# A change to a kernel

A Trainium2 kernel in Tile. Each change is traced through the code before it is run; then its result is given, and at the end why.

## The inputs

From the reference program:

~~~python
kernel_name = 'mk_decoder_preln_d1_seqx_r8_5a46d4'
~~~

The reference program's inputs, by name, type and shape:

~~~text
x: float32 [32, 128, 128]
ctx_1024: float32 [32, 128, 128]
L0_attn_W_attn: float32 [384, 128]
L0_attn_b_attn: float32 [384]
L0_attn_W_proj: float32 [128, 128]
L0_attn_b_proj: float32 [128]
L0_xattn_Wk: float32 [128, 128]
L0_xattn_Wv: float32 [128, 128]
L0_xattn_bv: float32 [128]
L0_xattn_Wq: float32 [128, 128]
L0_xattn_bq: float32 [128]
L0_xattn_Wo: float32 [128, 128]
L0_xattn_bo: float32 [128]
L0_ffn_router_w: float32 [8, 128]
L0_ffn_w_gate: float32 [8, 128, 256]
L0_ffn_w_up: float32 [8, 128, 256]
L0_ffn_w_down: float32 [8, 256, 128]
L0_ffn_sw_gate: float32 [128, 256]
L0_ffn_sw_up: float32 [128, 256]
L0_ffn_sw_down: float32 [256, 128]
L0_ffn_gate_w: float32 [1, 128]
~~~

## The kernel

This version passes the check below. Parts that the changes do not touch are left out, as marked.

~~~python
from contextlib import ExitStack
import concourse.bass as bass
import concourse.tile as tile
from concourse import mybir
from concourse.masks import make_identity
from concourse._compat import with_exitstack
FP = mybir.dt.float32
AF = mybir.ActivationFunctionType
ALU = mybir.AluOpType
AX = mybir.AxisListType
P = 128
NB = 4
NH = 16
HD = 8
NE = 8
FF = 256
EPS = 1e-5
TOP = 2
CAP = 30 * 128
GROUPS = ((0, 7), (7, 8))
STAGES = {1: 8, 2: 8, 3: 8, 4: 8, 5: 8, 6: 24, 7: 16}
MOST = 24
# ... lines 23 to 28 stand in the diff
WID = 320
S_BUFS = 3
SHARED = tuple(8 * c + 28 for c in range(8))
EXPERTS = {c: (8 * c + 21, 1.0) for c in range(1, 6)}
EXPERTS[6], EXPERTS[7] = (68, 0.5), (80, 0.5)
DENSE = 3
MIXED = 0,2
NORMS = {"a": 0, "x": 2, "f": 2}
URGE = 1
class Plan:
    LATE = {"pe": 0.3, "dve": 0.15, "act": 0.25, "pool": 0.2, "sp": 2.0}
    def __init__(self):
        self.items = []
        self.writers, self.readers = {}, {}
        self.before = {}
        self.pools = {}
        self.t = {}
    def own(self, key, tile_):
# ... lines 47 to 49 left out
    def add(self, engine, cost, rank, fn, r=(), w=(), late=None, claims=()):
        n = len(self.items)
        after = set()
        for key in r:
            after.update(self.writers.get(key, ()))
        for key in w:
            after.update(self.readers.get(key, ()))
        for key in w:
            if key in r or self.readers.get(key):
                self.before[key] = self.writers.get(key, []) + self.readers.get(key, [])
                self.writers[key] = []
                self.readers[key] = []
            after.update(self.before.get(key, ()))
            self.writers.setdefault(key, []).append(n)
        for key in r:
            if key not in w:
                self.readers.setdefault(key, []).append(n)
        late = self.LATE[engine] if late is None else late
        keys = tuple(sorted(set(r) | set(w) | set(claims), key=str))
        place, rank = rank if isinstance(rank, tuple) else (rank, rank)
        self.items.append((engine, cost, rank, fn, after, keys, late, place))
    def emit(self, look=0.25, ahead=12):
# ... lines 72 to 81 left out
        at = [0.0] * len(items)
# ... lines 83 to 89 left out
        out, behind = set(), 0
        while ready:
            best = {}
            while by_rank[behind] in out:
                behind += 1
            until = items[by_rank[behind]][7] + ahead
            for n in ready:
                engine, cost, rank, fn, after, keys, late, place = items[n]
                t = max(at[n], free.get(engine, 0.0))
                ok = place <= until
# ... lines 100 to 109 left out
                if ok:
                    best.setdefault(engine, []).append((t, rank, n))
            assert best, ("no item can begin", sorted((items[n][2], items[n][5]) for n in ready))
            picks = []
            for engine, c in best.items():
                first = min(c)[0]
                t, rank, n = min(
                    (x for x in c if x[0] <= first + look), key=lambda x: (x[1], x[2])
# ... lines 118 to 129 left out
            end = t + cost
            free[engine] = end
            done = end + late
# ... lines 133 to 137 left out
            for m in then[n]:
                at[m] = max(at[m], done)
# ... lines 140 to 146 left out
def kernel_body(
    ctx: ExitStack,
    tc: tile.TileContext,
    x: bass.AP,
    ctxT: bass.AP,
    wqkvT: bass.AP,
    b_attn: bass.AP,
    wprojT: bass.AP,
    b_proj: bass.AP,
    wk: bass.AP,
    wv: bass.AP,
    bv: bass.AP,
    wq: bass.AP,
    bq: bass.AP,
    woT: bass.AP,
    bo: bass.AP,
    rwT: bass.AP,
    w_all: bass.AP,
    w_down: bass.AP,
    sw_gate: bass.AP,
    sw_up: bass.AP,
    sw_down: bass.AP,
    rope_q: bass.AP,
    rope_k: bass.AP,
    perm: bass.AP,
    causal: bass.AP,
    rank: bass.AP,
    part: bass.AP,
    tri: bass.AP,
    ids: bass.AP,
# ... lines 177 to 182 stand in the diff
    nc = tc.nc
    B = x.shape[0]
    NCH = B // NB
    TC = NB * P
    PSUM = bass.MemoryType.PSUM
    const = ctx.enter_context(tc.tile_pool(name="const", bufs=1))
    keep = ctx.enter_context(tc.tile_pool(name="keep", bufs=1))
    xs = []
    for c in range(NCH):
        xs.append(keep.tile([P, NB, P], FP, tag=f"x{c}", name=f"x{c}"))
    gate_all = keep.tile([P, NCH, NB], FP, tag="gate", name="gate_all")
    def load_chunk(c, engine=nc.sync, lo=0, hi=NB):
        engine.dma_start(
            out=xs[c][:, lo:hi], in_=x[c * NB + lo : c * NB + hi].rearrange("b t d -> t b d")
        )
    def load(shape, src, name, engine=None, dtype=FP):
        t = const.tile(shape, dtype, tag=name, name=name)
        (engine or nc.sync).dma_start(out=t, in_=src)
        return t
    plan = Plan()
    T = plan.t
    I32 = mybir.dt.int32
    U32 = mybir.dt.uint32
    def due(rank, name, shape, src, dtype=FP):
        t = const.tile(shape, dtype, tag=name, name=name)
        plan.own(name, t)
        plan.add("sp", 0.4, rank, lambda: nc.sync.dma_start(out=t, in_=src), w=[name])
        return t
# ... lines 211 to 215 left out
    rq_sb = load([P, 4, 4, QB], rope_q, "ropeq", nc.scalar)
    causal_sb = load([P, QB], causal, "causal", nc.scalar)
    for c in range(NCH):
        plan.own(("x", c), xs[c])
        if c:
            plan.add("sp", 0.4, 8 * c - 14, lambda c=c: load_chunk(c), w=[("x", c)])
    perm_sb = due(-7, "perm", [P, P], perm)
    wproj_sb = due(-7, "wproj", [P, P], wprojT)
    bproj_sb = due(-7, "bproj", [P, P], b_proj.partition_broadcast(P))
    wk_sb = due(-6, "wk", [P, P], wk)
    wq_sb = due(-6, "wq", [P, P], wq)
    bq_col = due(-6, "bqcol", [P, 1], bq.rearrange("(p o) -> p o", o=1))
    wv_sb = due(-5, "wv", [P, P], wv)
    wo_sb = due(-5, "wo", [P, P], woT)
    bvx_col = due(-5, "bvxcol", [P, 1], bv.rearrange("(p o) -> p o", o=1))
    bo_sb = due(-5, "bo", [P, P], bo.partition_broadcast(P))
    rw_sb = due(-1, "rw", [P, NE + 1], rwT)
    rank_sb = due(-1, "rank", [P, NE], rank.partition_broadcast(P))
# ... lines 234 to 239 stand in the diff
    wgu_sb = const.tile([P, 1, 2, FF], FP, tag="wgu", name="wgu_sb")
    wd_sb = const.tile([P, NE + 1, 2, P], FP, tag="wd", name="wd_sb")
    plan.own("sw", wgu_sb)
    plan.own("ew", wgu_sb)
    def load_shared():
        nc.sync.dma_start(out=wgu_sb[:, 0, 0, :], in_=sw_gate)
        nc.sync.dma_start(out=wgu_sb[:, 0, 1, :], in_=sw_up)
        nc.sync.dma_start(
            out=wd_sb[:, NE], in_=sw_down.rearrange("(k p) d -> p k d", p=P)
        )
    plan.add("sp", 1.2, 4, load_shared, w=["sw"])
    def load_experts():
        nc.sync.dma_start(
            out=wd_sb[:, :NE], in_=w_down.rearrange("e (k p) d -> p e k d", p=P)
        )
    plan.add("sp", 1.2, 14, load_experts, w=["ew"])
    dram = ctx.enter_context(tc.tile_pool(name="dram", bufs=1, space=bass.MemoryType.DRAM))
    rows_d, res_d = [], []
    for f in range(len(GROUPS)):
        rows_d.append(
            dram.tile([NE * CAP + P, ROW], FP, tag=f"rows{f}", name=f"rows_d{f}")
        )
        res_d.append(dram.tile([NOWHERE, P], FP, tag=f"res{f}", name=f"res_d{f}"))
        plan.own(("rows", f), rows_d[f])
# ... lines 264 to 272 left out
    nc.scalar.activation(warm, warm, AF.Exp)
# ... lines 274 to 283 left out
    for n in range(3):
        prs.append(keep.tile([P, 2, WID], FP, tag=f"pr{n}", name=f"pr{n}"))
    rank_b = rank_sb.unsqueeze(1).to_broadcast([P, NB, NE])
    def rows(t):
        return t.unsqueeze(1).to_broadcast([P, NB, P])
# ... lines 289 to 304 left out
    for n in range(3):
        plan.own(("pr", n), prs[n])
    def tiles(pool, tag, bufs, shape, home=None):
        home = home or tag
        def of(*at):
            key = (tag, *at)
# ... lines 311 to 316 left out
        return of
# ... lines 318 to 325 left out
    k_pm = tiles(ps_m, "pm", 8 - 2 * S_BUFS, [P, TC])
# ... lines 327 to 341 left out
    k_vo = tiles(wp, "vo", 2, [P, NB, P])
# ... lines 343 to 350 left out
    def rows4(t):
        return t if len(t.shape) == 3 else t.rearrange("p (b k) -> p b k", b=NB)
# ... lines 353 to 356 left out
    def folded(col, col_key, w_key, b_key, nm, rank):
        t, pm = held([P, P], f"bias_{nm}"), k_pm("fold", nm)
        plan.add(
            "pe", 0.4, rank,
            lambda: nc.tensor.matmul(
                T[pm][:, 0:P], col.to_broadcast([P, P]), T[w_key], start=True, stop=True
            ),
            r=[*col_key, w_key], w=[pm],
        )
        plan.add(
            "dve", 0.25, rank,
            lambda: nc.vector.tensor_tensor(t, T[pm][:, 0:P], T[b_key], ALU.add),
            r=[pm, b_key], w=[f"bias_{nm}"],
# ... lines 370 to 372 left out
    box_sb = folded(bvx_col, ["bvxcol"], "wo", "bo", "o", 1)
    wqk_sb, wvo_sb = held([P, P], "wqk"), held([P, P], "wvo")
    bqk_col = held([P, 1], "bqk")
    SCALE = float(P) ** -0.5
# ... lines 377 to 380 left out
    def scaled_q():
        nc.vector.tensor_scalar(wqk_sb, T[pm_q][:, 0:P], SCALE, None, ALU.mult)
        nc.vector.tensor_scalar(bqk_col, T[pm_q][:, P : P + 1], SCALE, None, ALU.mult)
# ... lines 384 to 394 left out
    def layernorm(nm, c, rank, xn=None, at=None):
# ... lines 396 to 398 left out
        at = at or (lambda: T[xn])
        def stats():
            for i in range(NB):
                nc.vector.bn_stats(T[st][:, i, :], xs[c][:, i, :])
# ... lines 403 to 407 left out
        def shift():
            nc.vector.scalar_tensor_tensor(
                T[mr], T[mv][:, :, 0], -1.0, T[rs], ALU.mult, ALU.mult
            )
        def scaled():
            for i in range(m):
                nc.scalar.activation(
                    at()[:, i, :], xs[c][:, i, :], AF.Identity,
                    bias=T[mr][:, i : i + 1], scale=T[rs][:, i : i + 1],
                )
        def wide(t):
            return t.unsqueeze(2).to_broadcast([P, NB - m, P])
        def centred():
            nc.gpsimd.tensor_tensor(
                at()[:, m:], xs[c][:, m:], wide(T[mv][:, m:, 0]), ALU.subtract
            )
        def stretched():
            nc.gpsimd.tensor_tensor(at()[:, m:], at()[:, m:], wide(T[rs][:, m:]), ALU.mult)
# ... lines 426 to 435 left out
    def transposed(src, dst, nm, c, rank, at=None):
        pm = k_pm(nm, c)
        at = at or (lambda: T[src])
        def turn():
            for i in range(NB):
                nc.tensor.transpose(T[pm][:, i * P : (i + 1) * P], at()[:, i, :], ident)
        plan.add("pe", 0.66, rank, turn, r=[src], w=[pm], claims=[dst])
        plan.add("act", 0.62, rank, lambda: nc.scalar.copy(T[dst], T[pm]), r=[pm], w=[dst])
    def product(lhsT, rhs, nm, c, rank, *dst, also=()):
        pm = k_pm(nm, c)
        plan.add(
            "pe", 1.1, rank,
            lambda: nc.tensor.matmul(T[pm], lhsT, T[rhs], start=True, stop=True),
            r=[rhs, *also], w=[pm], claims=dst,
        )
        return pm
    def tokens(lhsT, rhs, nm, c, rank, *dst, also=()):
        pm = k_pm(nm, c)
        def go():
            for i in range(NB):
                t = slice(i * P, (i + 1) * P)
                nc.tensor.matmul(T[pm][:, t], T[lhsT][:, t], rhs, start=True, stop=True)
        plan.add("pe", 1.1, rank, go, r=[lhsT, *also], w=[pm], claims=dst)
        return pm
# ... lines 460 to 465 left out
    def first_part(part, lo, hi, rank, xn, xnT, qT):
        n, nm = hi - lo, f"a{part}"
        st, mv, rs, mr = k_st(nm), k_mv(nm), k_rs(nm), k_mr(nm)
        def stats():
            for i in range(n):
                nc.vector.bn_stats(T[st][:, i, :], xs[0][:, lo + i, :])
# ... lines 472 to 476 left out
        def shift():
            nc.vector.scalar_tensor_tensor(
                T[mr][:, 0:n], T[mv][:, 0:n, 0], -1.0, T[rs][:, 0:n], ALU.mult, ALU.mult
            )
        def scaled():
            for i in range(n):
                nc.scalar.activation(
                    T[xn][:, i, :], xs[0][:, lo + i, :], AF.Identity,
                    bias=T[mr][:, i : i + 1], scale=T[rs][:, i : i + 1],
                )
        plan.add("dve", 0.06 + 0.34 * n, rank, stats, r=[("x0", part)], w=[st, mv])
        plan.add("pool", 1.27, rank, root, r=[mv], w=[rs])
        plan.add("dve", 0.18, rank, shift, r=[mv, rs], w=[mr])
        plan.add("act", 0.53 * n, rank, scaled, r=[rs, mr, ("x0", part)], w=[xn, ("xn0", part)])
# ... lines 491 to 503 left out
        def spread():
            for g in range(4):
                t = slice(QB * g, QB * g + QB)
                nc.vector.scalar_tensor_tensor(
                    T["kz", 0][t, g, lo * P : hi * P].rearrange("p (b t) -> p b t", b=n),
                    T[pk][t, 0 : n * P].rearrange("p (b t) -> p b t", b=n), b_col[t, 1:2],
                    rk_sb[t].unsqueeze(1).to_broadcast([QB, n, P]), ALU.add, ALU.mult,
                )
        plan.add("pe", 0.06 + 0.14 * n, rank + 0.1, turn, r=[xn], w=[pt], claims=[xnT])
        plan.add(
            "act", 0.2 + 0.11 * n, rank + 0.1,
            lambda: nc.scalar.copy(T[xnT][:, 0 : n * P], T[pt][:, 0 : n * P]), r=[pt], w=[xnT],
        )
        plan.add("pe", 0.1 + 0.24 * n, rank + 0.2, queries, r=[xnT], w=[pq], claims=[qT])
# ... lines 518 to 526 left out
        plan.add("dve", 0.5 + 0.62 * n, rank + 0.3, spread, r=[pk], w=[("kz", 0), ("kz0", part)])
        return xnT, qT
    def first_qkv(rank):
        plan.own(("kz0", 0), None)
        small = (held3("xn_0", 1, P), held3("xnT_0", P), held3("qT_0", P))
        large = (k_xn("a", 0), k_xnT("a", 0), k_qT(0))
        parts = [
            (0, 1, *first_part(0, 0, 1, rank, *small)),
            (1, NB, *first_part(1, 1, NB, rank + 1, *large)),
        ]
        plan.add(
            "pool", 1.27, rank + 6,
            lambda: nc.gpsimd.tensor_tensor(xs[0], xs[0], rows(bp_sb), ALU.add),
# ... lines 540 to 542 left out
        for b in range(NB):
# ... lines 544 to 546 left out
            def widen(b=b - lo, qe=qe, qT=qT):
                nc.gpsimd.tensor_tensor(
                    T[qe],
                    two(T[qT])[:, b * P : (b + 1) * P]
                    .rearrange("p (i q) -> p i q", i=4).unsqueeze(2)
                    .to_broadcast([P, 4, 4, QB]),
                    rq_sb,
                    ALU.mult,
                )
            plan.add("pool", 1.26, rank + 0.4 + b, widen, r=[qT], w=[qe])
        v, pv = k_v(0), k_pm("v", 0)
        def go():
            for i in range(NB):
                lo, _, xnT, _ = parts[int(i >= 1)]
                nc.tensor.matmul(
                    T[pv][:, i * P : (i + 1) * P], T[xnT][:, (i - lo) * P : (i - lo + 1) * P],
                    wqkv_sb[:, 2 * P : 3 * P], start=True, stop=True,
                )
        plan.add("pe", 1.1, rank + 2.4, go, r=[parts[0][2], parts[1][2]], w=[pv], claims=[v])
        plan.add(
            "act", 0.62, rank + 2.4,
            lambda: nc.scalar.copy(T[v].rearrange("p b g j d -> p (b g j d)"), T[pv]),
            r=[pv], w=[v],
# ... lines 570 to 572 left out
    def placed(c, v, rank):
        vb = ("vbd", c % 2)
        cleared = [("clear", *vb)] if c == 1 else []
        for kb in range(4):
            for j in range(4):
                def place(kb=kb, j=j):
# ... lines 579 to 582 left out
                plan.add("pool", 0.3, rank + 4, place, r=[v, *cleared], w=[vb])
        return vb
    def self_qkv(c, rank):
# ... lines 586 to 588 left out
        plan.add(
            "pool", 1.27, rank + 3,
            lambda: nc.gpsimd.tensor_tensor(xs[c], xs[c], rows(bp_sb), ALU.add),
# ... lines 592 to 605 left out
        for b in range(NB):
            qe = k_qe(c, b)
            qes.append(qe)
            def widen(b=b, qe=qe):
                nc.gpsimd.tensor_tensor(
                    T[qe],
                    T[qT][:, b].rearrange("p (i q) -> p i q", i=4).unsqueeze(2)
                    .to_broadcast([P, 4, 4, QB]),
                    rq_sb,
                    ALU.mult,
# ... lines 616 to 620 left out
        plan.add(
            "dve", 0.8, rank + 2.2,
            lambda: nc.vector.scalar_tensor_tensor(
                T[kT], T[pk].rearrange("p (b t) -> p b t", b=NB), b_col[:, 1:2],
                rows(rk_sb), ALU.add, ALU.mult,
# ... lines 626 to 628 left out
        def spread():
# ... lines 630 to 634 left out
        if True:
            plan.add(
                "sp", 2.0, rank + 2.2, spread,
# ... lines 638 to 641 left out
        pv = tokens(xnT, wqkv_sb[:, 2 * P : 3 * P], "v", c, rank + 2.4, v)
        plan.add(
            "act", 0.62, rank + 2.4,
            lambda: nc.scalar.copy(T[v].rearrange("p b g j d -> p (b g j d)"), T[pv]),
            r=[pv], w=[v],
# ... lines 647 to 649 left out
    def keys(s, i, dense):
        if not dense:
            return T[s][:, :, LAY * i : LAY * i + QB * (i + 1)]
        bank, at = ((0, 160), (1, 128), (1, 32), (0, 0))[i]
        return T[s][:, bank].rearrange("p (g k) -> p g k", g=2)[:, :, at : at + QB * (i + 1)]
    def heads(c, b, h, qkv, n, first):
# ... lines 656 to 658 left out
        s, nm, pr, pT = k_s(n), k_nm(n), ("pr", n % 3), k_pT(n)
# ... lines 660 to 678 left out
        plan.add(
            "pe", 1.4 if kz else 0.95, n - URGE, scores, r=[qe, key], w=[s],
            claims=[nm, den],
        )
        def maxima():
            if kz:
                diag = T[s].rearrange("p u (g i k) -> p (u g) i k", g=2, i=4)[:, :, 1:3, QB:]
                mask = causal_sb.unsqueeze(1).unsqueeze(1).to_broadcast([P, 4, 2, QB])
            else:
                diag = T[s].rearrange("p g (i k) -> p g i k", i=4)[:, :, :, 0:QB]
                mask = causal_sb.unsqueeze(1).unsqueeze(1).to_broadcast([P, 2, 4, QB])
            nc.vector.tensor_tensor(diag, diag, mask, ALU.min)
            for i in range(4):
                nc.vector.tensor_reduce(
                    T[nm][:, :, i], keys(s, i, bool(kz)), AX.X, ALU.max, negate=True
                )
        plan.add("dve", 1.45, n - URGE, maxima, r=[s], w=[s, nm])
        def exponentials():
            for i in range(4):
                for gg in range(2):
                    e = slice(AT[i], AT[i] + QB * (i + 1))
                    nc.scalar.activation(
                        T[pr][:, gg, e], keys(s, i, bool(kz))[:, gg, :], AF.Exp, bias=T[nm][:, gg, i : i + 1],
                        accum_out=T[den][:, b, i, 2 * h + gg : 2 * h + gg + 1],
                    )
        plan.add("act", 2.6, n - URGE, exponentials, r=[s, nm], w=[pr, den])
        plan.add(
            "dve", 0.82, n + 0.5 - URGE,
            lambda: nc.vector.transpose(flat(T[pT]), flat(T[pr])),
            r=[pr], w=[pT],
# ... lines 709 to 712 left out
        pTs = (first, pT)
        def values():
            for kb, lo in ((0, 0), (0, 1), (1, 1), (2, 2), (3, 3)):
                n = 4 - lo if lo else 1
                for g in range(4):
                    a = AT[lo] + QB * kb
                    src = T[pTs[g // 2]][:, g % 2, a : a + QB]
                    if n > 1:
                        src = bass.AP(
# ... lines 722 to 732 left out
        plan.add("pe", 0.9, n + 0.6 - URGE, values, r=[*pTs, vb], w=[y], claims=[yr])
        plan.add(
            "act", 0.3, n + 0.6 - URGE, lambda: nc.scalar.copy(T[yr][:, b, :], T[y][:, 0:P]),
            r=[y], w=[yr],
        )
    def self_out(c, qkv, rank):
# ... lines 739 to 745 left out
        plan.add(
            "pool", 0.6, rank,
            lambda: nc.gpsimd.tensor_copy(
                T[rx], T[rd].unsqueeze(2).to_broadcast([P, NB * NH, HD])
# ... lines 750 to 756 left out
        pr = product(perm_sb, rt, "rd", c, rank, rT, also=["perm"])
        plan.add("act", 0.62, rank, lambda: nc.scalar.copy(T[rT], T[pr]), r=[pr], w=[rT])
        plan.add(
            "pool", 1.27, rank,
            lambda: nc.gpsimd.tensor_tensor(T[yT], flat(T[yr]), T[rT], ALU.mult),
            r=[yr, rT], w=[yT],
        )
        residual(yT, wproj_sb, "o", c, rank, "wproj")
    def residual(lhsT, w, nm, c, rank, key):
        po = tokens(lhsT, w, nm, c, rank, also=[key])
        plan.add(
            "dve", 0.68, rank,
            lambda: nc.vector.tensor_tensor(flat(xs[c]), T[po], flat(xs[c]), ALU.add),
            r=[po, ("x", c)], w=[("x", c)],
        )
    def context(c, rank):
        ct, vo = k_ct(c), k_vo(c)
        plan.add(
            "sp", 0.4, rank,
            lambda: nc.sync.dma_start(out=T[ct], in_=ctxT[:, c * TC : (c + 1) * TC]),
            w=[ct],
# ... lines 778 to 790 stand in the diff
        pq = product(wqk_sb, xnT, "xq", c, rank + 1, xq, also=["wqk"])
        plan.add(
            "act", 0.73, rank + 1,
            lambda: nc.scalar.activation(
                T[xq], T[pq], AF.Identity, bias=bqk_col, scale=1.0
            ),
            r=[pq, "bqk"], w=[xq],
        )
        s, nm, pr, den, rd = k_pm("xs", c), k_xnm(c), k_xpr(c), k_xden(c), k_xrd(c)
        def scores():
            for i in range(NB):
                t = slice(i * P, (i + 1) * P)
                nc.tensor.matmul(T[s][:, t], T[xq][:, t], T[xk][:, t], start=True, stop=True)
        plan.add("pe", 1.1, rank + 2, scores, r=[xq, xk], w=[s], claims=[nm, pr, den])
        plan.add(
            "dve", 0.68, rank + 2,
            lambda: nc.vector.tensor_reduce(T[nm], rows4(T[s]), AX.X, ALU.max, negate=True),
            r=[s], w=[nm],
        )
        def exponentials():
            for i in range(NB):
                nc.scalar.activation(
                    T[pr][:, i, :], T[s][:, i * P : (i + 1) * P], AF.Exp,
                    bias=T[nm][:, i : i + 1], accum_out=T[den][:, i : i + 1],
                )
        plan.add("act", 1.55, rank + 2, exponentials, r=[s, nm], w=[pr, den])
# ... lines 817 to 821 left out
        plan.add(
            "pool", 1.04, rank + 2,
            lambda: nc.gpsimd.tensor_tensor(
                T[pr], T[pr], T[rd].unsqueeze(2).to_broadcast([P, NB, P]), ALU.mult
            ),
            r=[pr, rd], w=[pr],
        )
        transposed(pr, xpT, "tp", c, rank + 3)
# ... lines 830 to 837 left out
        plan.add(
            "dve", 0.68, rank + 3,
            lambda: nc.vector.tensor_tensor(flat(xs[c]), T[pc], flat(xs[c]), ALU.add),
            r=[pc, ("x", c)], w=[("x", c)],
        )
    def once(inst, group):
        tc.declare_no_dep(inst.ins, group=group, reason="distinct rows")
        tc.add_to_no_dep_group(group, inst.ins)
    def scatter(dst, index, src, group, bound):
        once(
            nc.gpsimd.indirect_dma_start(
                out=dst, out_offset=bass.IndirectOffsetOnAxis(ap=index, axis=0),
                in_=src, in_offset=None, bounds_check=bound, oob_is_err=False,
            ),
            group,
        )
    k_xr = tiles(wp, "xr", 2, [P, NB, TOP, ROW])
    k_acc = tiles(sm, "acc", 2, [P, NB + 1, NE])
    all_rows = NE * CAP + P
    def route(c, rank):
        xr = k_xr(c)
        layernorm("f", c, rank, xn=xr, at=lambda: T[xr][:, :, 0, 0:P])
        transposed(
            xr, ("xn3", c), "tf", c, rank + 1, at=lambda: T[xr][:, :, 0, 0:P]
        )
        pm = k_pm("pl", c)
        def small(nm, *shape, dtype=FP):
            key = (nm, c)
            plan.tile(
                key, nm, 2,
# ... lines 868 to 882 stand in the diff
            return t.unsqueeze(1).to_broadcast([P, TOP, NB, NE])
        def logits():
            for i in range(NB):
                nc.tensor.matmul(
                    T[pm][:, i * (NE + 1) : (i + 1) * (NE + 1)],
                    T["xn3", c][:, i * P : (i + 1) * P], rw_sb, start=True, stop=True,
                )
        plan.add("pe", 1.1, rank + 1, logits, r=[("xn3", c), "rw"], w=[pm], claims=[mx, ex])
        def shifted():
# ... lines 892 to 899 stand in the diff
            r=[("gate", c)], w=[("gate", c)],
        )
        plan.add(
            "pool", 0.2, rank + 2.5,
            lambda: nc.gpsimd.tensor_scalar(
                gate_all[:, c, :], gate_all[:, c, :], 1.0, 0.25, ALU.add, ALU.mult
            ),
# ... lines 907 to 937 stand in the diff
        def sums():
# ... lines 939 to 951 stand in the diff
            o = T[pr][:, 0 : NB * NE]
            nc.tensor.matmul(
                o, tri_sb, T[any_].rearrange("p b e -> p (b e)"), start=True, stop=False
            )
            nc.tensor.matmul(
# ... lines 957 to 978 stand in the diff
            r=[("xn", c), xr], w=[("xn", c, 1)],
        )
        plan.add(
            "pool", 0.25, rank + 2,
            lambda: nc.gpsimd.tensor_copy(
                T[xr][:, :, :, ROW - 1].bitcast(I32), ids_sb[:, NB * c : NB * c + NB, :]
            ),
            r=[xr, "ids"], w=[("xn", c, 2)],
        )
        for i in range(NB):
            for k in range(TOP):
                def send(i=i, k=k):
                    scatter(
                        rows_d[half], T[index][:, k, i : i + 1], T[xr][:, i, k, :],
                        f"rows{int(half)}", all_rows - 1,
                    )
                plan.add(
                    "pool", 1.27, rank + 4, send,
                    r=[xr, index, ("xn", c, 1), ("xn", c, 2)], w=[("rows", half)], late=2.2,
                )
        return acc
    def one_tile(nm, f, shape, dtype=FP, bufs=1):
        plan.tile(
            (nm, f), nm, bufs,
            lambda: sm.tile(shape, dtype, tag=nm, name=f"{nm}_{f}", bufs=bufs),
        )
        return (nm, f)
    zero, base = held([P, NE], "zero"), held([P, NE + 1], "base")
    upto = held([P, NE + 1], "upto")
    nc.vector.memset(zero, 0.0)
    nc.vector.memset(base[:, NE : NE + 1], float(CAP * NE))
    nc.vector.memset(upto[:, 0:1], 0.0)
    def tiling(c, f, last, done, rank):
        n, end = STAGES[c], c + 1 == GROUPS[f][1]
        icnt = one_tile("icnt", c, [P, NE], I32)
        full = one_tile("full", c, [P, NE], I32)
        have, cum = one_tile("have", c, [P, NE]), one_tile("cum", c, [P, NE])
        step = one_tile("step", c, [P, NE])
        plan.tile(
            ("tcmp", c), "tcmp", 1,
            lambda: sm.tile([P, MOST, NE], FP, tag="tcmp", name=f"tcmp_{c}", bufs=1),
        )
        tcmp = ("tcmp", c)
        te, tt = one_tile("te", c, [P, MOST]), one_tile("tt", c, [P, MOST])
        ei = one_tile("ei", c, [P, MOST], I32, 2)
        oi = one_tile("oi", c, [P, MOST], I32, 2)
        taken = None if end else one_tile("done", c, [P, NE], FP, 2)
        pn = k_pm("n", c)
        plan.add(
            "pe", 0.2, rank + 2,
            lambda: nc.tensor.matmul(
                T[pn][:, 0:NE], ones_sb, T[last][:, NB, :], start=True, stop=True
            ),
# ... lines 1032 to 1039 stand in the diff
            some = T[tcmp][:, 0:n]
            nc.vector.tensor_scalar(T[full], T[icnt], 7, None, ALU.logical_shift_right)
            if done:
                nc.vector.tensor_tensor(T[have], T[full], T[done], ALU.subtract)
            else:
                nc.vector.tensor_copy(T[have], T[full])
            nc.vector.tensor_tensor_scan(T[cum], T[have], zero, 0.0, ALU.add, ALU.add)
            nc.vector.tensor_tensor(
                some, T[cum].unsqueeze(1).to_broadcast(wide),
                count_sb[:, 0, 0:n].unsqueeze(2).to_broadcast(wide), ALU.is_le,
            )
            nc.vector.tensor_reduce(T[te][:, 0:n], some, AX.X, ALU.add)
            nc.vector.tensor_scalar(T[ei][:, 0:n], T[te][:, 0:n], float(NE - 1), None, ALU.min)
            nc.vector.tensor_tensor(T[step], T[full], T[cum], ALU.subtract)
            nc.vector.scalar_tensor_tensor(
                base[:, 0:NE], T[step], float(P), first_sb, ALU.mult, ALU.add
            )
            nc.vector.tensor_tensor(T[step], base[:, 1:], base[:, 0:NE], ALU.subtract)
            nc.vector.tensor_tensor(
                some, some, T[step].unsqueeze(1).to_broadcast(wide), ALU.mult
            )
            nc.vector.tensor_reduce(T[tt][:, 0:n], some, AX.X, ALU.add)
            nc.vector.scalar_tensor_tensor(
                T[oi][:, 0:n], count_sb[:, 1, 0:n], base[:, 0:1], T[tt][:, 0:n],
                ALU.add, ALU.add,
            )
            if end:
                nc.vector.tensor_scalar(
                    T[oi][:, 0:n], T[oi][:, 0:n], float(NE * CAP), None, ALU.min
                )
            if taken:
                nc.vector.tensor_scalar(upto[:, 1:], T[cum], float(n), None, ALU.min)
                nc.vector.tensor_tensor(T[taken], upto[:, 1:], upto[:, 0:NE], ALU.subtract)
                if done:
                    nc.vector.tensor_tensor(T[taken], T[taken], T[done], ALU.add)
# ... lines 1075 to 1088 stand in the diff
                nc.vector.tensor_reduce(T[nown], T[npad], AX.X, ALU.add)
                nc.vector.tensor_tensor(T[ipad], T[nown], part_sb[:, 0:2], ALU.add)
                nc.vector.tensor_scalar(
                    T[ipad][:, 0:1], T[ipad][:, 0:1], 3, None, ALU.logical_shift_right
                )
                nc.vector.tensor_copy(T[iown], T[nown][:, 1:2])
                nc.vector.tensor_scalar(T[iown], T[iown], 7, None, ALU.bitwise_and)
                nc.vector.tensor_scalar(
                    T[nown][:, 0:1], T[iown], part_sb[:, 2:3], 8.0, ALU.add, ALU.is_ge
                )
                nc.vector.scalar_tensor_tensor(
                    T[ipad][:, 1:2], T[nown][:, 0:1], float(1 << 20), T[ipad][:, 1:2],
# ... lines 1101 to 1107 stand in the diff
            plan.add(
                "sp", 0.4, rank + 2,
                lambda: nc.sync.dma_start(
                    out=T[pad_sb].rearrange("p b k f -> p (b k) f"), in_=pad
                ),
                r=[last], w=[pad_sb],
            )
            def fill():
                scatter(
                    rows_d[f], T[ipad][:, 1:2].bitcast(U32), T[pad_sb][:, 0, 0, :],
                    f"rows{f}", all_rows - 1,
                )
                scatter(
                    rows_d[f].rearrange("(n s) f -> n (s f)", s=8),
                    T[ipad][:, 0:1].bitcast(U32),
                    T[pad_sb].rearrange("p b k f -> p (b k f)"), f"rows{f}", all_rows // 8 - 1,
                )
            plan.add(
                "pool", 2.54, rank + 5, fill, r=[ipad, pad_sb, ("spare", f)],
                w=[("rows", f)], late=2.2,
            )
        plan.add("dve", 2.7, rank + 4, table, r=[icnt, *more], w=keys + ([taken] if taken else []))
        return (ei, oi), taken
    k_h = tiles(wp, "h", 2, [P, TC])
    def swish(th, gu, out):
        g, u = gu
        nc.vector.scalar_tensor_tensor(out, th, 1.0, g, ALU.add, ALU.mult)
        nc.vector.tensor_tensor(out, out, u, ALU.mult)
    def shared(c, rank):
        hs = [k_h(c, 0), k_h(c, 1)]
        for k in range(2):
# ... lines 1139 to 1145 left out
            plan.add("pe", 2.05, rank, into, r=[("xn3", c), "sw"], w=[s], claims=[h])
# ... lines 1147 to 1164 left out
        plan.add("pe", 2.3, rank + 0.5, out_of, r=[*hs, ("gate", c)], w=[po])
        def onto():
            for i in range(NB):
                nc.vector.scalar_tensor_tensor(
                    xs[c][:, i, :], T[po][:, i * P : (i + 1) * P],
                    gate_all[:, c, i : i + 1], xs[c][:, i, :], ALU.mult, ALU.add,
                )
        plan.add("dve", 1.15, rank + 0.5, onto, r=[po, ("gate", c), ("x", c)], w=[("x", c)])
# ... lines 1173 to 1177 left out
    def registers(engine, into, tab, c, n, most):
        _, got = nc.values_load_multi_w_load_instructions(
            T[tab][0:1, n : n + 4], engines=[engine], min_val=0, max_val=most,
            skip_runtime_bounds_check_because="the table's entries are bounded by how it is made",
        )
        for k in range(4):
            into[c, n + k] = got[k]
    def experts(c, f, i, tables, rank, n):
        ei, oi = tables
        part = 0.5 * n
# ... lines 1188 to 1208 left out
        for k in range(n):
            plan.add(
                "sp", 0.55, rank - 4,
                lambda k=k: nc.sync.dma_start(
                    out=T[xt][:, k, :], in_=rows_d[f][bass.ds(from_sp[c, i + k], P), :]
                ),
                r=[("rows", f), ("sp", c, q)], w=[xt],
            )
            plan.add(
                "sp", 0.5, rank - 3,
                lambda k=k: nc.sync.dma_start(
                    out=T[ws[k]],
                    in_=w_all[bass.ds(which[c, i + k], 1)].rearrange("e p f -> p (e f)"),
# ... lines 1222 to 1228 left out
        plan.add("pe", 0.43 * part, rank - 0.5, over, r=[xt], w=[px], claims=[xe])
        plan.add(
            "act", 0.08 + 0.32 * part, rank - 0.5,
            lambda: nc.scalar.copy(T[xe][:, 0:n].rearrange("p k t -> p (k t)"), T[px][:, 0 : n * P]),
# ... lines 1233 to 1241 left out
        plan.add("pe", 2.05 * part, rank, into, r=[xe, *ws], w=[s], claims=[h])
        plan.add(
            "act", 0.1 + 0.5 * part, rank,
# ... lines 1245 to 1247 left out
        plan.add(
            "dve", 0.16 + 1.22 * part, rank,
# ... lines 1250 to 1252 left out
        def out_of():
            for k in range(n):
                for m in range(2):
                    nc.tensor.matmul(
                        T[s][:, k, FF : FF + P], T[h][:, k, m * P : (m + 1) * P],
                        wd_sb[:, bass.ds(from_pe[c, i + k], 1), m, :]
# ... lines 1259 to 1261 left out
        plan.add("pe", 1.08 * part, rank + 0.7, out_of, r=[h, ("pe", c, q), "ew"], w=[s])
        plan.add(
            "dve", 0.08 + 0.35 * part, rank + 0.7,
            lambda: nc.vector.tensor_tensor(
                T[xt][:, 0:n, 0:P], T[s][:, 0:n, FF : FF + P],
                T[xt][:, 0:n, P : P + 1].to_broadcast([P, n, P]), ALU.mult,
# ... lines 1268 to 1270 left out
        for k in range(n):
            plan.add(
                "pool", 1.27, rank + 0.7,
                lambda k=k: scatter(
                    res_d[f], T[xt][:, k, ROW - 1 : ROW].bitcast(U32), T[xt][:, k, 0:P],
# ... lines 1276 to 1279 left out
    def gather(c, rank):
        f, at = int(c >= GROUPS[1][0]), c * TC
# ... lines 1282 to 1284 left out
        for lo, hi, engine, queue in parts:
            for k, z in enumerate(zs):
                plan.add(
                    engine, 0.45, rank,
                    lambda z=z, k=k, lo=lo, hi=hi, queue=queue: queue.dma_start(
                        out=rows4(T[z])[:, lo:hi],
                        in_=res_d[f][TOP * at : TOP * (at + TC), :]
                        .rearrange("(t k b) d -> t k b d", k=TOP, b=NB)[:, k, lo:hi],
                    ),
                    r=[("res", f)], w=[(z, lo)], claims=[z], late=3.0,
                )
        for lo, hi, engine, queue in parts:
            for z in zs:
                plan.add(
                    "dve", 0.1 + 0.15 * (hi - lo), rank,
                    lambda z=z, lo=lo, hi=hi: nc.vector.tensor_tensor(
                        xs[c][:, lo:hi], xs[c][:, lo:hi], rows4(T[z])[:, lo:hi], ALU.add
                    ),
                    r=[(z, lo), ("x", c)], w=[("x", c), ("sum", c, lo)], claims=[z],
                )
            plan.add(
                engine, 0.5, rank + 0.5,
                lambda lo=lo, hi=hi, queue=queue: queue.dma_start(
                    out=out[c * NB + lo : c * NB + hi].rearrange("b t d -> t b d"),
                    in_=xs[c][:, lo:hi],
# ... lines 1310 to 1313 left out
    for c in range(NCH):
# ... lines 1315 to 1317 left out
        for b in range(NB):
            first = None
            for h in range(2):
                first = heads(c, b, h, qkv, n0 + 2 * b + h, first)
# ... lines 1322 to 1338 left out
def _constants():
    import numpy as np
    T, d = P, HD
    theta = np.float32(1.0) / np.float32(10000.0) ** (
        np.float32(2.0) * np.arange(0, d // 2, dtype=np.float32) / np.float32(d)
    )
    ang = np.arange(1, T + 1, dtype=np.float32)[:, None] * theta[None, :].astype(np.float32)
# ... lines 1346 to 1359 left out
    ).astype(np.float32)
    rank = np.arange(NE, 0, -1).astype(np.float32)
    n = np.arange(P)
    tri = (n[:, None] < n[None, :]).astype(np.float32)
    c, b = np.arange(32) // NB, np.arange(32) % NB
    ids = (
        ((c * P + n[:, None]) * TOP * NB + b)[:, :, None] + NB * np.arange(TOP)
    ).astype(np.int32)
    pad = np.zeros((P, 8, ROW), np.float32)
    pad[:, :, ROW - 1] = (NOWHERE + n[:, None]).astype(np.int32).view(np.float32)
    each = np.stack([n // 16, n // 8], axis=1)
    mine = (each[:, :, None] == np.arange(NE)).astype(np.float32)
    part = np.stack(
        [n // 16 * CAP + n % 16 * 8 + 8, np.where(n < 64, n // 8 * CAP + n % 8, 1 << 20), n % 8],
        axis=1,
    ).astype(np.float32)
    first = (CAP * np.arange(NE)).astype(np.float32)
    count = np.stack([np.arange(MOST), P * np.arange(MOST)]).astype(np.float32)
# ... lines 1378 to 1384 stand in the diff
    import concourse.bacc as bacc
    from concourse.bass_utils import run_bass_kernel_spmd as run
    a = {k: np.asarray(v) for k, v in inputs.items()}
    pre = "L0_"
    arrays = {
        "x": a["x"],
        "ctxT": a["ctx_1024"].reshape(-1, P).T,
        "wqkvT": a[pre + "attn_W_attn"].T,
        "b_attn": a[pre + "attn_b_attn"],
        "wprojT": a[pre + "attn_W_proj"].T,
        "b_proj": a[pre + "attn_b_proj"],
        "wk": a[pre + "xattn_Wk"],
        "wv": a[pre + "xattn_Wv"],
        "bv": a[pre + "xattn_bv"],
        "wq": a[pre + "xattn_Wq"],
        "bq": a[pre + "xattn_bq"],
        "woT": a[pre + "xattn_Wo"].T,
        "bo": a[pre + "xattn_bo"],
# ... lines 1403 to 1412 left out
    for name, v in arrays.items():
        v = np.ascontiguousarray(v)
        feed[f"in_{name}_dram"] = v
        args.append(
            nc.dram_tensor(
                f"in_{name}_dram", v.shape, mybir.dt.from_np(v.dtype), kind="ExternalInput"
            ).ap()
        )
    args.append(nc.dram_tensor("out_0_dram", a["x"].shape, FP, kind="ExternalOutput").ap())
# ... lines 1422 to 1425 left out
~~~

## The check

Each version is built for the chip and then run in the instruction-level simulator with its race detector on. The run must end, and the outputs must be finite and agree with the reference within bounds. A version can fail by a data race, a semaphore race, a deadlock, NaN or inf, wrong values, a read of memory that it has not written, or a refusal by the build. The simulator fills memory that was never written with NaN and refuses most reads of bytes that still belong to an earlier tile. Tile gives a tile its slot at its first write; tiles of one tag take their slots in the order in which the code first writes them, while other ready work may be reordered; a deadlock over slots is found when the kernel is built. The race detector takes semaphore waits and drains, with what follows from them, as order. Queue order serves between TensorE's matmuls and transposes, except in the row-tile case below; on another engine it does not order a compute instruction's write after an earlier compute instruction's read, whatever the distance. It also counts as data races, when nothing orders them, two engines on one PSUM bank and 32-partition quadrant, reads included; two matmuls from different row tiles of one tiling mode into one bank and quadrant; and two Pool instructions in which different Q7 cores both read or both write the same 16 partitions, the cores being counted from each operand's start partition. A wait on an engine's compute instruction covers its earlier compute instructions. Most reads of SBUF or PSUM bytes last written under another tensor's name are refused, padding included.

## Change 1, to the kernel above

~~~diff
--- before.py
+++ after.py
@@ -23,6 +23,7 @@
 NEED = {6: 23, 7: 15}
 ROW = 130
 NOWHERE = 8192
+BIG = 1.0e18
 QB = 32
 LAY = 96
 AT = (64, 0, 96, 192)
@@ -177,6 +178,7 @@
     pad: bass.AP,
     mine: bass.AP,
     first: bass.AP,
+    spread: bass.AP,
     count: bass.AP,
     out: bass.AP,
 ):
@@ -234,6 +236,7 @@
     tri_sb = due(-1, "tri", [P, P], tri)
     ids_sb = due(-1, "ids", [P, NB * NCH, TOP], ids, I32)
     first_sb = due(-1, "first", [P, NE], first.partition_broadcast(P))
+    spread_sb = due(-1, "spread", [P, NE], spread.partition_broadcast(P))
     part_sb = due(15, "part", [P, 3], part)
     mine_sb = due(15, "mine", [P, 2, NE], mine)
     count_sb = due(5, "count", [P, 2, MOST], count.partition_broadcast(P))
@@ -778,13 +781,18 @@
         )
         pv = tokens(ct, wvo_sb, "vo", c, rank + 8, vo, also=["wvo"])
         plan.add(
-            "dve", 0.69, rank + 8,
-            lambda: nc.vector.tensor_tensor(T[vo], rows4(T[pv]), rows(box_sb), ALU.add),
-            r=[pv, "bias_o"], w=[vo],
+            "act", 0.62, rank + 8,
+            lambda: nc.scalar.copy(T[vo].rearrange("p b d -> p (b d)"), T[pv]),
+            r=[pv], w=[vo],
         )
         return ct, vo
     def cross(c, rank, xk, xv):
         xn = layernorm("x", c, rank)
+        plan.add(
+            "pool", 1.27, rank + 2,
+            lambda: nc.gpsimd.tensor_tensor(xs[c], xs[c], rows(box_sb), ALU.add),
+            r=[("x", c), "bias_o"], w=[("x", c)],
+        )
         xnT = k_xnT("x", c)
         transposed(xn, xnT, "tx", c, rank + 1)
         xq = k_xq(c)
@@ -868,15 +876,12 @@
                 lambda: sm.tile([P, *shape], dtype, tag=nm, name=f"{nm}_{c}", bufs=2),
             )
             return key
-        mx, ex, sd, ri, pb = (
-            small("rmx", NB), small("rex", NB, NE), small("rsd", NB), small("rri", NB),
-            small("rpb", NB, NE),
-        )
-        rest = small("rrest", NB, NE)
+        mx, ex, sd, ri = small("rmx", NB), small("rex", NB, NE), small("rsd", NB), small("rri", NB)
+        far, rest = small("rfar", NB, NE), small("rrest", NB, NE)
         m, hit, low = small("rm", NB), small("rhit", NB, NE), small("rlow", NB)
         one, any_ = small("rone", TOP, NB, NE), small("rany", NB, NE)
-        at, got = small("rat", NB, NE), small("rgot", TOP, NB, NE)
-        place, index = small("rplace", TOP, NB), small("rindex", TOP, NB, dtype=U32)
+        wt, got = small("rwt", TOP, NB), small("rgot", TOP, NB, NE)
+        index = small("rindex", TOP, NB, dtype=U32)
         def wide(t):
             return t.unsqueeze(2).to_broadcast([P, NB, NE])
         def both(t):
@@ -892,8 +897,8 @@
             pl = T[pm][:, 0 : NB * (NE + 1)].rearrange("p (b e) -> p b e", b=NB)
             nc.vector.tensor_copy(gate_all[:, c, :], pl[:, :, NE])
             nc.vector.tensor_reduce(T[mx], pl[:, :, 0:NE], AX.X, ALU.max)
-            nc.vector.tensor_tensor(T[ex], pl[:, :, 0:NE], wide(T[mx]), ALU.subtract)
-        plan.add("dve", 0.55, rank + 1, shifted, r=[pm], w=[mx, ex, ("gate", c)])
+            nc.vector.tensor_tensor(T[far], pl[:, :, 0:NE], wide(T[mx]), ALU.subtract)
+        plan.add("dve", 0.55, rank + 1, shifted, r=[pm], w=[mx, far, ("gate", c)])
         plan.add(
             "act", 0.2, rank + 2,
             lambda: nc.scalar.activation(gate_all[:, c, :], gate_all[:, c, :], AF.Tanh, scale=0.5),
@@ -907,31 +912,32 @@
             r=[("gate", c)], w=[("gate", c)],
         )
         plan.add(
-            "act", 0.25, rank + 1, lambda: nc.scalar.activation(T[ex], T[ex], AF.Exp),
-            r=[ex], w=[ex],
-        )
-        def first_max(p, k):
-            nc.vector.tensor_reduce(T[m], p, AX.X, ALU.max)
-            nc.vector.tensor_tensor(T[hit], p, wide(T[m]), ALU.is_equal)
-            nc.vector.tensor_tensor(T[hit], T[hit], rank_b, ALU.mult)
+            "act", 0.25, rank + 1, lambda: nc.scalar.activation(T[ex], T[far], AF.Exp),
+            r=[far], w=[ex],
+        )
+        def lowest(k):
             nc.vector.tensor_reduce(T[low], T[hit], AX.X, ALU.max)
             nc.vector.tensor_tensor(T[one][:, k], T[hit], wide(T[low]), ALU.is_equal)
         def best():
+            nc.vector.scalar_tensor_tensor(T[hit], T[far], BIG, rank_b, ALU.mult, ALU.add)
+            lowest(0)
+        plan.add("dve", 0.62, rank + 2, best, r=[far, "rank"], w=[hit, low, one])
+        def second():
+            nc.vector.scalar_tensor_tensor(
+                T[rest], T[one][:, 0], -3.0e38, T[far], ALU.mult, ALU.add
+            )
+            nc.vector.tensor_reduce(T[m], T[rest], AX.X, ALU.max)
+            nc.vector.tensor_tensor(T[hit], T[rest], wide(T[m]), ALU.is_equal)
+            nc.vector.tensor_tensor(T[hit], T[hit], rank_b, ALU.mult)
+            lowest(1)
+            nc.vector.tensor_tensor(T[any_], T[one][:, 0], T[one][:, 1], ALU.add)
+        plan.add(
+            "dve", 1.5, rank + 2, second, r=[far, one, "rank"], w=[rest, m, hit, low, one, any_],
+        )
+        def share():
             nc.vector.tensor_reduce(T[sd], T[ex], AX.X, ALU.add)
             nc.vector.reciprocal(T[ri], T[sd])
-            nc.vector.tensor_tensor(T[pb], T[ex], wide(T[ri]), ALU.mult)
-            first_max(T[pb], 0)
-        plan.add("dve", 1.4, rank + 2, best, r=[ex, "rank"], w=[sd, ri, pb, m, hit, low, one])
-        def second():
-            nc.vector.scalar_tensor_tensor(
-                T[rest], T[one][:, 0], -2.0, T[pb], ALU.mult, ALU.add
-            )
-            first_max(T[rest], 1)
-            nc.vector.tensor_tensor(T[any_], T[one][:, 0], T[one][:, 1], ALU.add)
-        plan.add(
-            "dve", 1.2, rank + 2, second, r=[pb, one],
-            w=[rest, m, hit, low, one, any_],
-        )
+        plan.add("dve", 0.35, rank + 2, share, r=[ex], w=[sd, ri])
         acc = k_acc(c)
         half = c >= GROUPS[1][0]
         prev = k_acc(c - 1) if c not in (g[0] for g in GROUPS) else None
@@ -939,13 +945,13 @@
             if prev:
                 nc.gpsimd.tensor_copy(T[acc][:, 0, :], T[prev][:, NB, :])
             else:
-                nc.gpsimd.memset(T[acc][:, 0, :], 0.0)
+                nc.gpsimd.tensor_copy(T[acc][:, 0, :], spread_sb)
             for i in range(NB):
                 nc.gpsimd.tensor_tensor(
                     T[acc][:, i + 1, :], T[acc][:, i, :], T[any_][:, i, :], ALU.add
                 )
         plan.add(
-            "pool", 1.2, rank + 2, sums, r=[any_] + ([prev] if prev else []), w=[acc]
+            "pool", 1.2, rank + 2, sums, r=[any_, "spread"] + ([prev] if prev else []), w=[acc]
         )
         pr = k_pm("pr", c)
         def ranks():
@@ -957,22 +963,21 @@
                 o, ones_sb, T[acc][:, 0:NB, :].rearrange("p b e -> p (b e)"),
                 start=False, stop=True,
             )
-        plan.add("pe", 0.5, rank + 2, ranks, r=[any_, acc, "tri"], w=[pr], claims=[at, got, place, index])
+        plan.add("pe", 0.5, rank + 2, ranks, r=[any_, acc, "tri"], w=[pr], claims=[got, wt, index])
         def weights():
-            nc.vector.scalar_tensor_tensor(T[got], T[one], 0.5, both(T[pb]), ALU.mult, ALU.mult)
-            nc.vector.tensor_reduce(
-                T[xr][:, :, :, P].rearrange("p b s -> p s b"), T[got], AX.X, ALU.add
-            )
-        plan.add("dve", 0.4, rank + 3, weights, r=[one, pb], w=[got, xr])
+            nc.vector.scalar_tensor_tensor(T[got], T[one], 0.5, both(T[ex]), ALU.mult, ALU.mult)
+            nc.vector.tensor_reduce(T[wt], T[got], AX.X, ALU.add)
+            nc.vector.tensor_tensor(
+                T[xr][:, :, :, P].rearrange("p b s -> p s b"), T[wt],
+                T[ri].unsqueeze(1).to_broadcast([P, TOP, NB]), ALU.mult,
+            )
+        plan.add("dve", 0.68, rank + 3, weights, r=[one, ex, ri], w=[got, wt, xr])
         def places():
-            nc.vector.tensor_tensor(
-                T[at], T[pr][:, 0 : NB * NE].rearrange("p (b e) -> p b e", b=NB),
-                first_sb.unsqueeze(1).to_broadcast([P, NB, NE]), ALU.add,
-            )
-            nc.vector.tensor_tensor(T[got], T[one], both(T[at]), ALU.mult)
-            nc.vector.tensor_reduce(T[place], T[got], AX.X, ALU.add)
-            nc.vector.tensor_copy(T[index], T[place])
-        plan.add("dve", 0.75, rank + 3, places, r=[pr, one, got, "first"], w=[at, got, place, index])
+            o = T[pr][:, 0 : NB * NE].rearrange("p (b e) -> p b e", b=NB)
+            nc.vector.tensor_tensor(T[got], T[one], both(o), ALU.mult)
+            with nc.allow_low_precision(reason="one of the terms is not zero, a whole number"):
+                nc.vector.tensor_reduce(T[index], T[got], AX.X, ALU.add)
+        plan.add("dve", 0.55, rank + 3, places, r=[pr, one, got], w=[got, index])
         plan.add(
             "act", 0.75, rank + 2,
             lambda: nc.scalar.copy(T[xr][:, :, 1, 0:P], T[xr][:, :, 0, 0:P]),
@@ -1032,8 +1037,9 @@
             r=[last], w=[pn], claims=[icnt],
         )
         def amount():
-            nc.vector.tensor_scalar(
-                T[icnt], T[pn][:, 0:NE], float(P - 1) if end else 0.0, None, ALU.add
+            nc.vector.scalar_tensor_tensor(
+                T[icnt], T[pn][:, 0:NE], float(P - 1) if end else 0.0, first_sb,
+                ALU.add, ALU.subtract,
             )
         def table():
             wide = [P, n, NE]
@@ -1075,14 +1081,14 @@
         more = ([done] if done else []) + ["count", "first"]
         keys = [full, have, cum, step, tcmp, te, tt, ei, oi, "base", "upto"]
         if not end:
-            plan.add("dve", 0.18, rank + 2, amount, r=[pn], w=[icnt])
+            plan.add("dve", 0.18, rank + 2, amount, r=[pn, "first"], w=[icnt])
         else:
             npad, ipad = one_tile("npad", f, [P, 2, NE]), one_tile("ipad", f, [P, 2], I32)
             nown, iown = one_tile("nown", f, [P, 2]), one_tile("iown", f, [P, 1], I32)
             ncnt = one_tile("ncnt", f, [P, NE])
             def behind():
                 amount()
-                nc.vector.tensor_copy(T[ncnt], T[pn][:, 0:NE])
+                nc.vector.tensor_tensor(T[ncnt], T[pn][:, 0:NE], first_sb, ALU.subtract)
                 nc.vector.tensor_tensor(
                     T[npad], T[ncnt].unsqueeze(1).to_broadcast([P, 2, NE]), mine_sb, ALU.mult
                 )
@@ -1101,7 +1107,7 @@
                     ALU.mult, ALU.add,
                 )
             plan.add(
-                "dve", 1.9, rank + 3.5, behind, r=[pn, "part", "mine"],
+                "dve", 1.9, rank + 3.5, behind, r=[pn, "part", "mine", "first"],
                 w=[icnt, ncnt, npad, nown, iown, ipad],
             )
             pad_sb = k_xr("pad", f)
@@ -1378,7 +1384,7 @@
     return {
         "rope_q": rope_q, "rope_k": fT, "perm": perm, "causal": causal, "rank": rank,
         "part": part, "tri": tri, "ids": ids, "pad": pad, "mine": mine,
-        "first": first, "count": count,
+        "first": first, "spread": first / P, "count": count,
     }
 def kernel(**inputs):
     import numpy as np
~~~

### Trace

1. Hunks in order.
   - `BIG = 1.0e18`: new constant.
   - Parameter `spread` between `first` and `count`.
   - `spread_sb`: `[P, NE]` in `const`, tag `spread`, 32 bytes per partition, loaded by `due`.
   - `context`: the evacuation of `pv` into `vo` moves from a DVE add to a ScalarE copy.
   - `cross`: Pool adds `box_sb` to `xs[c]`.
   - Router tiles: `rpb`, `rat`, `rplace` go; `rfar` `[P,NB,NE]` and `rwt` `[P,TOP,NB]` come.
   - `shifted` writes `far`; Exp goes `far` to `ex`.
   - `best`/`second` work on `far`; `share` makes `sd`, `ri`.
   - `sums` starts from `spread_sb` rather than 0.
   - `weights` scales by `ri`; `places` reduces straight into U32 `index`.
   - `amount`, `behind` subtract `first_sb`.
   - `_constants` returns `"spread": first / P`.

2. Arguments and names. The dictionary order is `"first", "spread", "count"`, the signature has `first`, `spread`, `count`, `out`. The loop `for name, v in arrays.items()` appends in that order, and the output is appended last. Could `spread` collide with the functions `def spread():`? Those sit inside `first_part` and `self_qkv`, so they are local there, and `due` receives the AP as `src` at once. `first` is float32, and dividing by the Python integer 128 stays float32: 0, 30, 60, …, 210.

3. Context copy. `nc.scalar.copy(T[vo].rearrange("p b d -> p (b d)"), T[pv])` has 512 elements on both sides, PSUM fp32 in, SBUF out, legal for ScalarE. `vo` is claimed by `tokens(..., vo, ...)` as before. Who now supplies the bias? The attention rows are normalised by `T[pr] * T[rd]`, so each sums to 1 and `pr @ (vo + box)` equals `pr @ vo + box`. The new Pool line supplies `box` once per token row. The algebra holds up to rounding.

4. Order of that Pool add. `layernorm("x", c, rank)` is added first and reads the old `xs[c]`; its statistics must not contain `box`. The item has `r=[("x", c), "bias_o"], w=[("x", c)]`; in `Plan.add` a key both read and written waits on its earlier writers and readers. The layernorm's `plan.add` lines are left out, but Tile tracks the tile accesses themselves in emitted order, and `self_qkv` adds `bp_sb` in the same form. The later `xs + pc` reads and writes `("x", c)`, so it follows. `box_sb` is `[P,P]`, widened by `rows` to `[P,NB,P]`; all operands are SBUF and start at partition 0, so each Q7 core keeps to its own 16 partitions. The add is ordered.

5. `best`. For the largest logit `far` is exactly 0, so `hit = 0 * 1e18 + rank`, between 1 and 8. Does another element come close? Logits near 1 differ by at least about 6e-8, giving about -6e10; even a difference of 1e-12 gives -1e6, still below 1. A large difference, 20, gives -2e19, finite. `low` is the rank of the first maximum and `is_equal` marks exactly one expert, ties included since ranks 8..1 are distinct.

6. `second`. `one[:,0] * -3.0e38 + far`: the chosen entry becomes about -3e38, above -3.4e38, so finite; the others remain `far` (`-0.0 + far`). `m` is the exact maximum of these, `hit` is 0 or rank, `lowest(1)` marks one. No infinity arises. It lists `far`, `one`, `"rank"` as reads, and overwriting `hit` and `low` comes after `best` through `one`.

7. Weights. `got = one * 0.5 * ex`, summed over NE into `wt` `[P,TOP,NB]`, times `ri` broadcast to the same shape and written to the `p s b` view of `xr[:, :, :, P]`. This is 0.5·ex/sum, the former 0.5·pb. `ri` comes from `share`, listed in `r=[one, ex, ri]`. Shapes agree.

8. Places. Initial `acc[:,0,:]` is 30e on each partition. `ones_sb` contracted over 128 partitions gives 3840e = `CAP*e`, the former `first_sb` value, provided `ones_sb` is all ones, as its use for counts needs. Chunk 0: `acc[:,i+1]` adds `any_`; the base stays inside every `acc[:,i]`, so each `b` gets `first` once, while the `tri` product adds none. Middle chunk 3: `prev`'s row `NB` carries the base over, again once. Chunk 7 starts group 1, `prev` is None, and the base is loaded anew. Sums are below 2^24, hence exact. `o` in PSUM is the single PSUM input beside `T[one]`; VectorE may take one PSUM tensor input.

9. `places` reduces into U32. Could the build refuse integer accumulation? The reduction is wrapped in `nc.allow_low_precision(...)`. Only one term is nonzero, whole, so the value converts exactly. The Trainium skill does not say anything of this guard; the printed line is meant precisely for that check, and a small doubt is left.

10. Counts. `pn = ones @ last[:, NB]` is now count + first. `amount` gives (pn + 127 or 0) - first, the old value; `behind` gives `ncnt = pn - first_sb`. Both readers of `pn` in the printed diff remove the base, and both items list `"first"`. `table` starts from `icnt`, and the `taken`/`done` logic is untouched.

11. Slots. `ex` now lives until `weights`, and `far` is not among the claims of `logits`. Can `shifted(c)` hold a `pm` bank while `far(c-2)` is occupied? `xr` has 2 buffers and `layernorm("f", c)` writes `xr(c)`, which needs the `send` items of c-2 done. Those read `index`, made by `places`, which reads `one` after `second(c-2)`; they also follow `weights(c-2)`. So `far(c-2)` has lost `best` and `second`, and `ex(c-2)` has lost `weights`, before `logits(c)` can run. Exp(c-2), the remaining reader of `far`, precedes `weights`. No cycle. Space falls: per buffer 288 bytes go and 160 come.

12. `spread_sb` before its read: `sums` lists `"spread"`, owned and written by `due` before any route is planned, and Tile waits on the DMA. The copy into `acc[:,0,:]` and the following adds are on the same partitions, with Tile's semaphores between.

13. Weighing. The riskiest new access is the reduction of a PSUM-derived product into U32 `index`; the `allow_low_precision` line and the exact whole-number base close it. The base added by `spread_sb` is removed at both consumers of `pn`. No fault is met first on the printed lines, so the forecast is a pass, with a residual risk in the build's checks.

Verdict before the run: it passes the check (chance of passing: 88 in 100).

### Result

The version passed the check.

## Why change 1 passed

A near version produced NaN or inf:

~~~text
NonfiniteError: rhit_0_1404 has 512 nonfinite elements, 12.5%
~~~

From that version to this one:

~~~diff
--- before.py
+++ after.py
@@ -916,11 +916,11 @@
             r=[far], w=[ex],
         )
-        def first(p, k):
-            nc.vector.scalar_tensor_tensor(T[hit], p, BIG, rank_b, ALU.mult, ALU.add)
+        def lowest(k):
             nc.vector.tensor_reduce(T[low], T[hit], AX.X, ALU.max)
             nc.vector.tensor_tensor(T[one][:, k], T[hit], wide(T[low]), ALU.is_equal)
-        plan.add(
-            "dve", 0.62, rank + 2, lambda: first(T[far], 0), r=[far, "rank"], w=[hit, low, one]
-        )
+        def best():
+            nc.vector.scalar_tensor_tensor(T[hit], T[far], BIG, rank_b, ALU.mult, ALU.add)
+            lowest(0)
+        plan.add("dve", 0.62, rank + 2, best, r=[far, "rank"], w=[hit, low, one])
         def second():
             nc.vector.scalar_tensor_tensor(
@@ -928,9 +928,10 @@
             )
             nc.vector.tensor_reduce(T[m], T[rest], AX.X, ALU.max)
-            nc.vector.tensor_tensor(T[rest], T[rest], wide(T[m]), ALU.subtract)
-            first(T[rest], 1)
+            nc.vector.tensor_tensor(T[hit], T[rest], wide(T[m]), ALU.is_equal)
+            nc.vector.tensor_tensor(T[hit], T[hit], rank_b, ALU.mult)
+            lowest(1)
             nc.vector.tensor_tensor(T[any_], T[one][:, 0], T[one][:, 1], ALU.add)
         plan.add(
-            "dve", 1.4, rank + 2, second, r=[far, one, "rank"], w=[rest, m, hit, low, one, any_],
+            "dve", 1.5, rank + 2, second, r=[far, one, "rank"], w=[rest, m, hit, low, one, any_],
         )
         def share():
~~~

The easiest place to break was the second pick. After `T[one][:, 0], -3.0e38, T[far]` the chosen expert's entry in `rest` is about -3e38, close to the fp32 limit of about 3.4e38. Nothing may scale it up afterwards. This version compares instead: `T[hit], T[rest], wide(T[m]), ALU.is_equal` gives 0 or 1, and the product with `rank_b` is at most 8. The multiplication by `BIG` stands only in `best`, on `far`, whose maximum is exactly 0 and whose other entries overflow only below about -3.4e20.

The near version called `first(T[rest], 1)` after subtracting `m`. The masked entry stayed near -3e38, and times 1e18 it became -inf in `hit`. The message fits: `hit` has 128·4·8 = 4096 elements, and one masked expert in eight per token gives 512, or 12.5%. The name `rhit_0` places it in chunk 0.

The deciding rule, fp32 range, follows from the constants in the code and is confirmed by the message. The moved base also holds: 128 · 30e = 3840e = `CAP` · e, subtracted in `amount` and `behind`. On a chip this is not run.

The trace in hindsight. The forecast was right. Step 6 decided it, with step 5: the masked entry is "about -3e38, above -3.4e38, so finite", and only a maximum and an equality follow. Step 13 named the U32 reduction as riskiest; the near run shows that the overflow was the nearer danger. Recounted: 288 and 160 bytes, 30e, 3840e, 4096 elements. Step 4 rested on left-out lines for the keys of `layernorm`, step 3 on those for the product with `vo`, step 2 on those that fill `arrays`, and step 8 on the contents of `ones_sb`. The pass settles the doubt over `allow_low_precision` and that no slot cycle was found.

To carry over. When a change multiplies scores by a large constant to break ties, follow every value that reaches the product, masked sentinels near the fp32 limit included, and check that each stays finite.
